# A change to a kernel

A Trainium2 kernel in raw Bass. Each change is traced through the code before it is run; then its result is given, and at the end why.

## The inputs

From the reference program:

~~~python
kernel_name = 'mk_conv_attn_hybrid_d2_conv_nchw256_a6ef21'
~~~

The reference program's inputs, by name, type and shape:

~~~text
x: float32 [4, 256, 64, 64]
L0_conv_Wq: float32 [256, 256]
L0_conv_bq: float32 [256]
L0_conv_Wk: float32 [256, 256]
L0_conv_bk: float32 [256]
L0_conv_Wv: float32 [256, 256]
L0_conv_bv: float32 [256]
L0_conv_Wo: float32 [256, 256]
L0_conv_bo: float32 [256]
L1_attn_Wp: float32 [128, 256]
L1_attn_bp: float32 [128]
L1_attn_Wg: float32 [1, 128]
L1_ffn_router_w: float32 [8, 256]
L1_ffn_w1: float32 [8, 256, 256]
L1_ffn_b1: float32 [8, 256]
L1_ffn_w2: float32 [8, 256, 256]
L1_ffn_b2: float32 [8, 256]
~~~

## The kernel

This version passes the check below. Parts that the changes do not touch are left out, as marked.

~~~python
import concourse.bass as bass
from concourse import mybir
from contextlib import ExitStack
LAG = {"N": -2, "A": -1, "V": -1, "B": 0, "C": 1, "D": 2, "E": 3, "S": 3}
EVERY = {}
def stage_runs(stage, at, blocks):
    return 0 <= at < blocks and at % EVERY.get(stage, 1) == 0
def stage_count(stage, at, blocks):
    return -(-min(max(at, 0), blocks) // EVERY.get(stage, 1))
class Iteration:
    def __init__(self, base, off, blocks):
        self.base, self.off, self.blocks = base, off, blocks
    def runs(self, stage):
        if self.base is not None:
            return True
        return stage_runs(stage, self.off - LAG[stage], self.blocks)
    def block(self, stage):
        at = self.off - LAG[stage]
        return at if self.base is None else self.base * 2 + at
    def pair(self, stage, back=0):
        at = (self.off - LAG[stage] - back) // 2
        return at if self.base is None else self.base + at
    def parity(self, stage):
        return (self.off - LAG[stage]) % 2
    def before(self):
        return Iteration(self.base, self.off - 1, self.blocks)
    def after(self):
        return Iteration(self.base, self.off + 1, self.blocks)
class Signal:
    def __init__(self, sem, order):
        self.sem, self.order = sem, order.split()
# ... lines 32 to 48 left out
    def wait(self, eng, it, event):
        if it.runs(event[0]):
            eng.wait_ge(self.sem, self.count(it, event))
    def wait_before(self, eng, it, event):
        n = self.count(it, event) - 1
        if it.base is not None or n > 0:
            eng.wait_ge(self.sem, n)
def hybrid(nc, x, wqT, wkT, wvT, wo, bq, bk, bv, bo, wpT, bp, wg, rwT, w1, b1, w2, b2, out):
# ... lines 57 to 59 left out
    i32 = mybir.dt.int32
# ... lines 61 to 63 left out
    AX = mybir.AxisListType
    P = 128
    NI, C, H, W = x.shape
    CC = C // P
    HW = H * W
    NT = NI * HW
    ROWS = 8
    BT = ROWS * W
    KT = BT // P
    IB = H // ROWS
    NB = NI * IB
    PW = W + 2
# ... lines 76 to 79 left out
    A = wpT.shape[1]
    E = rwT.shape[1]
    WIN = 64
    SCALE = float(C) ** -0.5
# ... lines 84 to 91 stand in the diff
    ov = out.rearrange("i (c p) h w -> p c i (h w)", p=P)
    ctx = ExitStack()
    with ctx:
        def sb(name, shape, dt=f32):
            return ctx.enter_context(nc.sbuf_tensor(name, shape, dt))
        def sem(name):
# ... lines 98 to 107 stand in the diff
        earlier = sb("earlier", [P, P], bf16)
# ... lines 109 to 114 stand in the diff
        rw_s = sb("rw_s", [P, CC, E])
# ... lines 116 to 134 left out
        blank = sb("blank", [P, 1, C])
        b1_all = sb("b1_all", [P, E, CC])
        places = sb("places", [P, NB * KT])
        XROWS = 3
        raw = sb("raw", [P, XROWS, CC, BT + 2 * W])
        expert_f = sb("expert_f", [P, NJ])
# ... lines 141 to 148 stand in the diff
        s_bank = [ctx.enter_context(nc.psum_tensor(f"s_bank{i}", [P, 512], f32)) for i in range(2)]
        t_bank = ctx.enter_context(nc.psum_tensor("t_bank", [P, 512], f32))
        o_bank = ctx.enter_context(nc.psum_tensor("o_bank", [P, 512], f32))
        prep = ExitStack()
        def pb(name, shape, dt=f32):
            return prep.enter_context(nc.sbuf_tensor(name, shape, dt))
# ... lines 155 to 176 left out
        pool_const = sem("pool_const")
# ... lines 178 to 236 left out
        with nc.Block() as block:
            @block.sync
            def _(eng):
                for dst, src in ((wq_s, wqT), (wk_s, wkT), (wv_s, wvT), (wo_s, wo), (wp_s, wpT), (rw_s, rwT)):
                    eng.dma_start(dst[:, :, :], src.rearrange("(c p) n -> p c n", p=P)).then_inc(w_in, 16)
                for dst, src in ((bq_s, bq), (bk_s, bk), (bv_s, bv), (bo_s, bo)):
                    eng.dma_start(dst[:, :, :], src.unsqueeze(2)).then_inc(w_in, 16)
                eng.dma_start(bp_s[:, :], bp).then_inc(w_in, 16)
                eng.dma_start(wg_s[:, :], wg).then_inc(w_in, 16)
                for i in range(XR):
                    eng.dma_start(xs[:, i, :, :], xv[:, :, i // IB, i % IB * BT:(i % IB + 1) * BT])\
                       .then_inc(x_seen[i], 16)
                load_rows(eng, 0)
                for i in range(EARLY):
                    eng.wait_ge(x_done[i], 1)
                    eng.dma_start(xs[:, i, :, :], xv[:, :, 1, i * BT:(i + 1) * BT]).then_inc(x_seen[i], 16)
                for blk in range(1, XROWS):
                    load_rows(eng, blk)
            @block.gpsimd
            def _(eng):
                done = 0
                eng.memset(ident[:, :], 0.0).then_inc(pool_const, 1)
# ... lines 259 to 262 left out
                eng.wait_ge(pool_const, done)
# ... lines 264 to 269 stand in the diff
                eng.memset(onesb[:, :], 1.0).then_inc(pool_const, 1)
# ... lines 271 to 275 left out
                eng.iota(expert_ids[:, :], pattern=[[1, E]], base=0, channel_multiplier=0,
# ... lines 277 to 283 stand in the diff
                eng.iota(base0[:, 0, :], pattern=[[1, E]], base=0, channel_multiplier=0,
                         allow_small_or_imprecise_dtypes=True).then_inc(pool_const, 1)
                done += 1
                eng.wait_ge(pool_const, done)
                eng.affine_select(out=ident[:, :], in_=ident[:, :], compare_op=ALU.not_equal, fill=1.0,
                                  base=0, pattern=[[-1, P]], channel_multiplier=1).then_inc(pool_const, 1)
# ... lines 290 to 342 left out
            def _(eng):
# ... lines 344 to 349 left out
                for c in range(CC):
                    cs = slice(c * P, c * P + P)
                    product(m_bank[c], slice(0, C), lambda d: wq_s[:, d, cs], lambda d: wk_s[:, d, :])
                    product(m_bank[c], slice(C, C + 1), lambda d: wk_s[:, d, cs], lambda d: bq_s[:, d, :])
                    product(m_bank[c], slice(C + 1, C + 2), lambda d: wq_s[:, d, cs], lambda d: bk_s[:, d, :])
# ... lines 355 to 361 stand in the diff
            def _(eng):
                eng.wait_ge(w_in, 16 * 12)
                eng.wait_ge(kept, 1)
                eng.wait_ge(fold, 1)
                for c in range(CC):
                    eng.activation(wqk[:, c, :], m_bank[c][:, 0:C], ACT.Copy, scale=-SCALE)
                    eng.activation(r_bias[:, c, :], m_bank[c][:, C:C + 1], ACT.Copy, scale=-SCALE)
                    eng.activation(wvo[:, c, C:C + 1], m_bank[c][:, C + 1:C + 2], ACT.Copy, scale=-SCALE)
                    eng.activation(wvo[:, c, 0:C], m_bank[2 + c][:, 0:C], ACT.Copy)
                    eng.activation(o_bias[:, c, :], m_bank[2 + c][:, C:C + 1], ACT.Identity, bias=bo_s[:, c, :])
                eng.activation(q_const[:, :], s_bank[0][:, 0:1], ACT.Copy, scale=-SCALE).then_inc(folded, 1)
                eng.wait_ge(folded, 1)
                for two, whole in ((wqk2, wqk), (wvo2, wvo)):
                    last = eng.activation(two[:, 0, :, :], whole[:, :, :], ACT.Copy)
                last.then_inc(folded, 1)
            @block.vector
            def _(eng):
                for c in range(CC):
                    last = eng.memset(wvo[:, c, C + 1:C + 2], 0.0)
# ... lines 381 to 387 stand in the diff
                eng.tensor_copy(far2[:, REAL:REAL + 4], far[:, :, 0])
# ... lines 389 to 409 left out
        def lb(name, shape, dt=f32):
            return loop1.enter_context(nc.sbuf_tensor(name, shape, dt))
# ... lines 412 to 425 left out
        TT = 4
        tt = lb("tt", [P, TT, KT, C])
# ... lines 428 to 435 left out
        xn1T = lb("xn1T", [P, CC, BT])
        pT = lb("pT", [P, BT])
        eg = lb("eg", [P, KT])
# ... lines 439 to 448 stand in the diff
# ... lines 449 to 451 left out
# ... lines 452 to 457 stand in the diff
        upto = normed[:, 0, NJ * E:NJ * E + E * E].rearrange("p (a b) -> p a b", b=E)
        ends = lb("ends", [P, E])
        past = normed[:, 0, 0:NJ * E].rearrange("p (a b) -> p a b", b=E)
# ... lines 461 to 473 stand in the diff
        w_late = sem("w_late")
        tails = sem("tails")
        spares = sem("spares")
        blanked = sem("blanked")
        zeroed = sem("zeroed")
        tailed = sem("tailed")
        jiota = sem("jiota")
# ... lines 481 to 484 left out
        orders = [" ".join(j for j in JOBS if bank_of[j] == i) for i in range(4)]
# ... lines 486 to 505 left out
# ... lines 506 to 513 stand in the diff
        sum_out = [sem(f"sum_out{i}") for i in range(TT)]
        scattered = [sem(f"scattered{i}") for i in range(2)]
        cleared = sem("cleared")
        def alone(eng, *waits):
            for s, v in waits:
                eng.wait_ge(s, v)
            eng.sem_inc(passed, 1)
# ... lines 521 to 530 left out
        def column(ap, at):
            return ap[:, at:at + 1] if isinstance(at, int) else ap[:, bass.ds(at, 1)]
        flat = "p a b -> p (a b)"
# ... lines 534 to 542 left out
        def lower_parts(eng, e):
            eng.wait_ge(split_h, e + 1)
            eng.tensor_tensor(w1l[:, e, :, :], w1_s[:, e, :, :].bitcast(f32), w1h[:, e, :, :].bitcast(f32),
# ... lines 546 to 555 stand in the diff
                          blanks[e * BT:(e + 1) * BT, :].rearrange("(p k) c -> p (k c)", k=KT)).then_inc(tails, 16)
        with nc.Block() as block:
            @block.sync
            def _(eng):
                eng.wait_ge(prepared, 1)
                def body(it):
# ... lines 562 to 580 left out
# ... lines 581 to 597 stand in the diff
                eng.wait_ge(blanked, 32 * E)
                for e in range(E // 2):
                    fill_tail(eng, e)
                for i in range(TT):
                    eng.wait_ge(sum_out[i], 16 * (NB // TT))
# ... lines 603 to 795 left out
            def _(eng):
# ... lines 797 to 864 left out
                def gated_upper(it, k):
                    if k == 0:
                        gate_step.wait(eng, it, "Cg")
                        full[bank_of["Cwin0"]].wait(eng, it.before(), "Cwin0")
                    eng.activation(wx[:, it.parity("C"), 0, k, :], xn1[:, k, :], ACT.Copy, scale=gg[:, k:k + 1])\
                       .then_inc(wx_high.sem, 1)
                def x_biased(it):
                    par, slot = it.parity("A"), it.block("A") % XROWS
                    for cc in range(CC):
# ... lines 874 to 879 stand in the diff
                    for k in range(KT):
                        row = tt[:, blk % TT, k, :]
                        last = eng.activation(row, row, ACT.Identity, bias=sum_bias[:, k:k + 1], scale=sum_scale[:, k:k + 1])
                    last.then_inc(sum_ready.sem, 1)
                def body(it):
# ... lines 885 to 933 left out
                    if a:
# ... lines 935 to 940 stand in the diff
                        take_at(it, 3)
                    if it.off == NB:
                        eng.wait_ge(w_experts, 16 * 2 * CC)
                        s_full[1].wait(eng, it.before(), "BS3")
# ... lines 945 to 949 left out
# ... lines 950 to 957 stand in the diff
                eng.memset(xn1[:, :, :], 0.0).then_inc(cleared, 1)
                eng.memset(tail_id[:, :, :, :], 0.0).then_inc(zeroed, 1)
                eng.memset(blank[:, :, :], 0.0).then_inc(zeroed, 1)
# ... lines 961 to 966 left out
                def done(sgn, last):
                    last.then_inc(sgn.sem, 1)
# ... lines 969 to 1001 left out
                        last = eng.tensor_scalar(tn[:, pd, k, 0:C], tt[:, it.block("D") % TT, k, :], mv4[:, 1, k, 0:1],
                                                 rs[:, 1, k:k + 1], ALU.subtract, ALU.mult)
# ... lines 1004 to 1068 left out
                def best_of(it):
# ... lines 1070 to 1073 left out
                    if image_of(it, 5):
                        group_variance(eng, image_of(it, 5), m_bank[i])
# ... lines 1076 to 1089 stand in the diff
                    for j in range(2):
# ... lines 1091 to 1098 left out
                    step(it, route, "Ewhere", eng.tensor_tensor(where[:, :, :],
                                                  m_bank[i][:, 0:KT * E].rearrange("p (a b) -> p a b", b=E),
                                                  base[:, :, :].broadcast_to([P, KT, E]), ALU.add))
# ... lines 1102 to 1112 left out
                def sending(it):
# ... lines 1114 to 1116 left out
                    step(it, route, "Eprod", last)
# ... lines 1118 to 1124 stand in the diff
                def x_seen_blocks(it):
# ... lines 1126 to 1219 left out
                def follow(ins):
                    n[0] += 1
                    ins.then_inc(tables, 1)
                    eng.wait_ge(tables, n[0])
# ... lines 1224 to 1242 left out
                eng.reduce_sum(expert_f[:, :], past[:, :, :], AX.X)
# ... lines 1244 to 1287 stand in the diff
                                sent, bass.IndirectOffsetOnAxis(slot_s[:, par, j, k:k + 1], 0),
                                tn[:, par, k, :], None).then_inc(scattered[par], 16)
# ... lines 1290 to 1309 left out
                def body(it):
                    n, a, c, d, s = (it.runs(x) for x in "NACDS")
                    if n:
                        halo_rows(it)
                    if d:
                        power(it, 1)
                    if c:
                        power(it, 0)
                    for i in range(2):
                        at_ = it.off + 4 - i
# ... lines 1320 to 1325 stand in the diff
                for i in range(2):
# ... lines 1327 to 1345 stand in the diff
        hh = eb("hh", [P, 2, CC, BT], f32r)
        hl = eb("hl", [P, 2, CC, BT], f32r)
        yy = eb("yy", [P, YB, KT, C])
# ... lines 1349 to 1355 stand in the diff
        h_full = [sig(f"h_full{i}", f"Hf{i}") for i in range(2)]
        hid_ready = [sig(f"hid_ready{i}", f"Hg{i}") for i in range(2)]
        hh_ready = [sig(f"hh_ready{i}", f"Hh{i}") for i in range(2)]
        hl_ready = [sig(f"hl_ready{i}", f"Hl{i}") for i in range(2)]
# ... lines 1360 to 1367 stand in the diff
        def tiles_loop(eng, n, body):
            for off in range(-3, n + 2):
                body(Iteration(None, off, n))
# ... lines 1371 to 1373 left out
        def rows_of(dram, row):
            return dram[bass.ds(row, BT), :].rearrange("(p k) c -> p (k c)", k=KT)
# ... lines 1376 to 1382 stand in the diff
                        slot = it.block("L") % XIN
                        row = entry(eng, row_i, it.block("L"), ROOM - BT)
                        user = it.before().before()
                        if user.runs("X"):
                            alone(eng, (dest_ready.sem, dest_ready.count(user, "Xd")))
                        xT_full[0].wait(eng, user, "Xt0")
                        xT_full[1].wait(eng, user, "Xt1")
                        eng.dma_start(xin[:, slot, :, :].rearrange(flat), rows_of(sent, row))\
                           .then_inc(rows_in[slot], 16)
                    if it.off == 0:
# ... lines 1393 to 1412 stand in the diff
            @block.tensor
            def _(eng):
# ... lines 1415 to 1455 left out
                def body(it):
                    h, y, x_ = it.runs("H"), it.runs("Y"), it.runs("X")
                    if h:
                        first(it, 0)
                        first(it, 1)
                    if x_:
                        turn(it)
                    if y:
                        e = entry(eng, expert_i, it.block("Y"), E - 1)
                        second(it, 0, e)
                        second(it, 1, e)
                tiles_loop(eng, NJ, body)
            @block.scalar
            def _(eng):
                eng.wait_ge(split, E)
                def body(it):
# ... lines 1472 to 1495 left out
                    if it.runs("H"):
                        for f in range(CC):
# ... lines 1498 to 1520 stand in the diff
                            eng.tensor_tensor(xl[:, par, c, :], xT_bank[c][:, :], xh[:, par, c, :].bitcast(f32),
                                              ALU.subtract).then_inc(xl_ready[c].sem, 1)
# ... lines 1523 to 1525 left out
                            eng.tensor_tensor(hl[:, it.parity("H"), f, :], hid[:, f, :],
                                              hh[:, it.parity("H"), f, :].bitcast(f32),
                                              ALU.subtract).then_inc(hl_ready[f].sem, 1)
                    if it.runs("Y"):
# ... lines 1530 to 1535 left out
                        for half in range(2):
                            y_full[half].wait(eng, it, f"Yf{half}")
                            eng.tensor_tensor(yy[:, slot, 2 * half:2 * half + 2, :],
# ... lines 1539 to 1637 stand in the diff
# ... lines 1638 to 1662 left out
~~~

## The check

Each version is built for the chip and then run in the instruction-level simulator with its race detector on. The run must end, and the outputs must be finite and agree with the reference within bounds. A version can fail by a data race, a semaphore race, a deadlock, NaN or inf, wrong values, a read of memory that it has not written, or a refusal by the build. The simulator fills memory that was never written with NaN and refuses most reads of bytes that still belong to an earlier tile.

## Change 1, to the kernel above

~~~diff
--- before.py
+++ after.py
@@ -84,8 +84,7 @@
     EPS, TOKEN_EPS = 1e-5, 1e-5
     FAR = 1e30
     CAP = NT + BT
-    NJ = 2 * NT // BT + E
-    NJ += NJ % 2
+    NJ = 2 * NT // BT + E - 1
     SPARE = NJ - 2 * NT // BT
     ROOM = E * CAP + SPARE * BT
     xv = x.rearrange("i (c p) h w -> p c i (h w)", p=P)
@@ -98,10 +97,12 @@
             return ctx.enter_context(nc.semaphore(name))
         def sig(name, order):
             return Signal(sem(name), order)
-        residual_v = nc.dram_tensor("residual", [NB, P, KT * C], f32).ap()
-        sent = nc.dram_tensor("sent", [ROOM, C + 2], f32).ap()
-        blanks = nc.dram_tensor("blanks", [E * BT, C + 2], f32).ap()
-        answers = nc.dram_tensor("answers", [2 * NT + 2 * (E + SPARE) * BT, C], f32).ap()
+        CR = C + 4
+        sums = nc.dram_tensor("sums", [NT + BT, C], f32).ap()
+        def sums_of(blk):
+            return sums[bass.ds(blk * BT, BT), :].rearrange("(p k) c -> p (k c)", k=KT)
+        sent = nc.dram_tensor("sent", [ROOM, CR], f32).ap()
+        blanks = nc.dram_tensor("blanks", [E * BT, CR], f32).ap()
         ident = sb("ident", [P, P])
         group = sb("group", [P, P])
         onesb = sb("onesb", [P, P], bf16)
@@ -109,6 +110,7 @@
         far2 = sb("far2", [P, NBR])
         edge = sb("edge", [P, 1])
         halves = sb("halves", [P, 2, 4])
+        wholes = sb("wholes", [P, 1, 4])
         expert_ids = sb("expert_ids", [P, E])
         wqk2 = sb("wqk2", [P, 2, CC, C], f32r)
         wvo2 = sb("wvo2", [P, 2, CC, C + 2], f32r)
@@ -141,8 +143,8 @@
         expert_i = sb("expert_i", [P, NJ], i32)
         row_i = sb("row_i", [P, NJ], i32)
         tail_i = sb("tail_i", [P, E], i32)
-        tail_id = sb("tail_id", [P, E + SPARE, KT, 2])
-        mix = sb("mix", [P, NB * KT, 2])
+        tail_id = sb("tail_id", [P, 1, KT, CR - C])
+        turn_i = sb("turn_i", [P, NJ - 1], i32)
         base = sb("base", [P, 1, E])
         base0 = sb("base0", [P, 1, E])
         m_bank = [ctx.enter_context(nc.psum_tensor(f"m_bank{i}", [P, 512], f32)) for i in range(4)]
@@ -264,6 +266,9 @@
                 eng.memset(halves[:, :, :], -0.5).then_inc(pool_const, 1)
                 done += 1
                 eng.wait_ge(pool_const, done)
+                eng.memset(wholes[:, :, :], -1.0).then_inc(pool_const, 1)
+                done += 1
+                eng.wait_ge(pool_const, done)
                 eng.memset(ones[:, :], 1.0).then_inc(pool_const, 1)
                 done += 1
                 eng.wait_ge(pool_const, done)
@@ -277,7 +282,7 @@
                          allow_small_or_imprecise_dtypes=True).then_inc(pool_const, 1)
                 done += 1
                 eng.wait_ge(pool_const, done)
-                eng.iota(places[:, :], pattern=[[2 * BT, NB], [2, KT]], base=0, channel_multiplier=2 * KT,
+                eng.iota(places[:, :], pattern=[[BT, NB], [1, KT]], base=0, channel_multiplier=KT,
                          allow_small_or_imprecise_dtypes=True).then_inc(pool_const, 1)
                 done += 1
                 eng.wait_ge(pool_const, done)
@@ -355,7 +360,7 @@
                     product(m_bank[2 + c], slice(0, C), lambda d: wv_s[:, d, cs], lambda d: wo_s[:, d, :])
                     product(m_bank[2 + c], slice(C, C + 1), lambda d: wo_s[:, d, cs], lambda d: bv_s[:, d, :])
                 product(s_bank[0], slice(0, 1), lambda d: bqb[:, d, :], lambda d: bk_s[:, d, :]).then_inc(fold, 1)
-                eng.wait_ge(pool_const, 22)
+                eng.wait_ge(pool_const, 23)
                 for n in range(2):
                     group_product(eng, 0, n, s_bank[1]).then_inc(g_sum, 1)
             @block.scalar
@@ -381,7 +386,7 @@
                 last.then_inc(kept, 1)
                 eng.wait_ge(w_in, 16 * 12)
                 eng.tensor_copy(bqb[:, :, :], bq_s[:, :, :].broadcast_to([P, CC, P])).then_inc(dve_const, 1)
-                eng.wait_ge(pool_const, 22)
+                eng.wait_ge(pool_const, 23)
                 eng.tensor_copy(band_cur[:, :], cur_s[:, :])
                 eng.tensor_copy(band_prev[:, :], prev_s[:, :])
                 eng.tensor_copy(far2[:, 0:REAL].rearrange("p (a b) -> p a b", b=W), far[:, :, 1:W + 1])
@@ -439,10 +444,14 @@
         gg = lb("gg", [P, KT])
         wx = lb("wx", [P, 2, 2, KT, C + 2], f32r)
         wden = lb("wden", [P, KT])
-        tn = lb("tn", [P, 2, KT, C + 2])
+        tn = lb("tn", [P, 2, KT, CR])
         tnT = lb("tnT", [P, CC, BT])
         logit = lb("logit", [P, KT, E])
-        best = lb("best", [P, NB * KT, 8])
+        best = lb("best", [P, KT, 8])
+        fall = lb("fall", [P, KT])
+        fell = lb("fell", [P, 2, KT])
+        less = lb("less", [P, KT])
+        more = lb("more", [P, KT])
         besti = lb("besti", [P, KT, 8], u32)
         idf = lb("idf", [P, KT, 2])
         hot = lb("hot", [P, 2, KT, E])
@@ -452,6 +461,10 @@
         slotf = lb("slotf", [P, 2, KT])
         slot_s = lb("slot_s", [P, 2, 2, KT], i32)
         jvec = lb("jvec", [P, NJ])
+        YB = 3
+        TURNS = -(-NJ // YB)
+        so_far = lb("so_far", [P, TURNS * YB])
+        same = lb("same", [P, NJ - 1])
         count = lb("count", [P, E])
         counti = lb("counti", [P, E], i32)
         tiles_of = lb("tiles_of", [P, E])
@@ -461,13 +474,6 @@
         hop = lb("hop", [P, E])
         hops = normed[:, 1, 0:NJ * E].rearrange("p (a b) -> p a b", b=E)
         row_f = lb("row_f", [P, NJ])
-        NR = NB * KT
-        fall = tnT[:, :, :].rearrange("p a b -> p (a b)")[:, 0:NR * 8].rearrange("p (r e) -> p r e", e=8)
-        spare_f = xn1T[:, :, :].rearrange("p a b -> p (a b)")
-        zsum = spare_f[:, 0:NR].rearrange("p (r e) -> p r e", e=1)
-        psum2 = spare_f[:, NR:2 * NR].rearrange("p (r e) -> p r e", e=1)
-        p12 = spare_f[:, 2 * NR:4 * NR].rearrange("p (r e) -> p r e", e=2)
-        sharing = sem("sharing")
         tables = sem("tables")
         split = sem("split")
         split_h = sem("split_h")
@@ -506,8 +512,10 @@
         band_ready = sig("band_ready", "Nbl")
         wden_ready = sig("wden_ready", tiles("Cwd"))
         sum_ready = sig("sum_ready", "DR")
-        route = sig("route", "Ewhere Ebase Eprod Eslotf Esl Dbest Dbesti Didf Dhot DM "
+        route = sig("route", "Ewhere Ebase Eprod Eslotf Esl Dbest Dbesti Dfall Didf Dhot DM "
                              "")
+        share = sig("share", "De")
+        tailed_rows = sig("tailed_rows", "Em Ep Es")
         main_ready = sig("main_ready", "Nmain")
         halo_ready = sig("halo_ready", "Nhalo")
         xb_ready = sig("xb_ready", "Axb")
@@ -546,10 +554,10 @@
                               ALU.subtract)
             eng.tensor_tensor(w2l[:, e, :, :], w2_s[:, e, :, :].bitcast(f32), w2h[:, e, :, :].bitcast(f32),
                               ALU.subtract).then_inc(split, 1)
-        def blank_rows(eng, rows, number, landed):
+        def blank_rows(eng, rows, landed):
             to = rows.rearrange("(p k) c -> p k c", k=KT)
             eng.dma_start(to[:, :, 0:C], blank[:, :, :].broadcast_to([P, KT, C])).then_inc(landed, 16)
-            eng.dma_start(to[:, :, C:C + 2], tail_id[:, number, :, :]).then_inc(landed, 16)
+            eng.dma_start(to[:, :, C:CR], tail_id[:, 0, :, :]).then_inc(landed, 16)
         def fill_tail(eng, e):
             row = eng.value_load(tail_i[0:1, e:e + 1], min_val=0, max_val=E * CAP)
             eng.dma_start(sent[bass.ds(row, BT), :].rearrange("(p k) c -> p (k c)", k=KT),
@@ -581,17 +589,19 @@
                     if it.base is None and it.off == 3:
                         eng.wait_ge(zeroed, 2)
                         eng.wait_ge(tailed, 1)
+                        eng.dma_start(sums[NT:NT + BT, :].rearrange("(p k) c -> p k c", k=KT),
+                                      blank[:, :, :].broadcast_to([P, KT, C])).then_inc(spares, 16)
                     e = it.off - 3
                     if 0 <= e < E:
-                        blank_rows(eng, blanks[e * BT:(e + 1) * BT, :], e, blanked)
+                        blank_rows(eng, blanks[e * BT:(e + 1) * BT, :], blanked)
                     if 0 <= e - E < SPARE:
                         at_ = E * CAP + (e - E) * BT
-                        blank_rows(eng, sent[at_:at_ + BT, :], e, spares)
+                        blank_rows(eng, sent[at_:at_ + BT, :], spares)
                     prior = it.before()
                     if prior.runs("D"):
                         blk = prior.block("D")
                         sum_ready.wait(eng, prior, "DR")
-                        eng.dma_start(residual_v[bass.ds(blk, 1), :, :], tt[:, blk % TT, :, :].rearrange(flat))\
+                        eng.dma_start(sums_of(blk), tt[:, blk % TT, :, :].rearrange(flat))\
                            .then_inc(sum_out[blk % TT], 16)
                 iterations(eng, body)
                 eng.wait_ge(tables, 1)
@@ -874,6 +884,10 @@
                         last = eng.activation(xb[:, par, cc, :], raw[:, slot, cc, W:W + BT], ACT.Identity,
                                               bias=o_bias[:, cc, :])
                     last.then_inc(xb_ready.sem, 1)
+                def fallen(it):
+                    route.wait(eng, it, "Dfall")
+                    tailed_rows.wait(eng, it.before(), "Em")
+                    eng.activation(fell[:, it.parity("D"), :], fall[:, :], ACT.Exp).then_inc(share.sem, 1)
                 def summed(it):
                     blk = it.block("D")
                     ln2_step.wait(eng, it, "Dss")
@@ -935,6 +949,8 @@
                         value_taken(it, 4)
                     if b:
                         expo(it, 3)
+                    if d:
+                        fallen(it)
                     if a:
                         value_taken(it, 3)
                     if b:
@@ -950,8 +966,6 @@
                 eng.wait_ge(blanked, 32 * E)
                 for e in range(E // 2, E):
                     fill_tail(eng, e)
-                eng.wait_ge(sharing, 1)
-                eng.activation(fall[:, :, :], fall[:, :, :], ACT.Exp).then_inc(sharing, 1)
             @block.vector
             def _(eng):
                 eng.wait_ge(prepared, 1)
@@ -1076,14 +1090,15 @@
                     eng.tensor_copy(logit[:, :, :].rearrange(flat), m_bank[i][:, 0:KT * E])\
                        .then_inc(taken[i].sem, 1)
                     alone(eng, (taken[i].sem, taken[i].count(it, "Drouter")))
-                    at_ = it.block("D") * KT
                     for k in range(KT):
-                        last = eng.max(best[:, at_ + k, :], logit[:, k, :])
+                        last = eng.max(best[:, k, :], logit[:, k, :])
                     last.then_inc(route.sem, 1)
                     alone(eng, (route.sem, route.count(it, "Dbest")))
                     for k in range(KT):
-                        last = eng.max_index(besti[:, k, :], best[:, at_ + k, :], logit[:, k, :])
+                        last = eng.max_index(besti[:, k, :], best[:, k, :], logit[:, k, :])
                     done(route, last)
+                    share.wait(eng, it.before(), "De")
+                    done(route, eng.tensor_tensor(fall[:, :], best[:, :, 1], best[:, :, 0], ALU.subtract))
                 def choices(it):
                     route.wait(eng, it, "Dbesti")
                     step(it, route, "Didf", eng.tensor_copy(idf[:, :, :], besti[:, :, 0:2]))
@@ -1118,7 +1133,6 @@
                     done(route, eng.reduce_sum(slotf[:, :, :], prod[:, :, :, :], AX.X))
                     if blk >= 2:
                         eng.wait_ge(scattered[pe], it.pair("E") * (32 * KT))
-                    eng.tensor_copy(tn[:, pe, :, C], places[:, bass.ds(blk * KT, KT)])
                     eng.tensor_copy(tn[:, pe, :, C + 1], idf[:, :, 0])
                     route.wait(eng, it, "Eslotf")
                     done(route, eng.tensor_copy(slot_s[:, pe, :, :], slotf[:, :, :]))
@@ -1244,44 +1258,44 @@
                 follow(eng.reduce_sum(row_f[:, :], hops[:, :, :], AX.X))
                 follow(eng.scalar_tensor_tensor(row_f[:, :], jvec[:, :], float(BT), row_f[:, :], ALU.mult, ALU.add))
                 follow(eng.tensor_scalar(expert_f[:, :], expert_f[:, :], float(E - 1), None, ALU.min))
+                eng.wait_ge(jiota, 2)
+                follow(eng.tensor_tensor(same[:, :], expert_f[:, 1:NJ], expert_f[:, 0:NJ - 1], ALU.is_equal))
+                eng.scalar_tensor_tensor(turn_i[:, :], same[:, :], -16.0 * KT, so_far[:, 0:NJ - 1], ALU.mult, ALU.add)
                 eng.tensor_copy(expert_i[:, :], expert_f[:, :])
                 follow(eng.tensor_copy(row_i[:, :], row_f[:, :]))
-                eng.tensor_tensor(fall[:, :, :], best[:, :, :], best[:, :, 0:1].broadcast_to([P, NR, 8]), ALU.subtract)\
-                   .then_inc(sharing, 1)
                 for e in range(2, E):
                     lower_parts(eng, e)
-                eng.wait_ge(sharing, 2)
-                eng.reduce_sum(zsum[:, :, 0], fall[:, :, :], AX.X).then_inc(sharing, 1)
-                eng.wait_ge(sharing, 3)
-                eng.reciprocal(zsum[:, :, :], zsum[:, :, :]).then_inc(sharing, 1)
-                eng.wait_ge(sharing, 4)
-                eng.tensor_tensor(p12[:, :, :], fall[:, :, 0:2], zsum[:, :, :].broadcast_to([P, NR, 2]), ALU.mult)\
-                   .then_inc(sharing, 1)
-                eng.wait_ge(sharing, 5)
-                eng.tensor_tensor(psum2[:, :, :], p12[:, :, 0:1], p12[:, :, 1:2], ALU.add).then_inc(sharing, 1)
-                eng.wait_ge(sharing, 6)
-                eng.tensor_scalar(psum2[:, :, :], psum2[:, :, :], 1e-12, None, ALU.max).then_inc(sharing, 1)
-                eng.wait_ge(sharing, 7)
-                eng.reciprocal(psum2[:, :, :], psum2[:, :, :]).then_inc(sharing, 1)
-                eng.wait_ge(sharing, 8)
-                eng.tensor_tensor(mix[:, :, :], p12[:, :, :], psum2[:, :, :].broadcast_to([P, NR, 2]), ALU.mult)
             @block.gpsimd
             def _(eng):
                 eng.wait_ge(prepared, 1)
                 eng.wait_ge(cleared, 5)
                 eng.iota(jvec[:, :], pattern=[[1, NJ]], base=0, channel_multiplier=0,
                          allow_small_or_imprecise_dtypes=True).then_inc(jiota, 1)
+                eng.iota(so_far[:, :], pattern=[[16 * KT, TURNS], [0, YB]], base=16 * KT, channel_multiplier=0,
+                         allow_small_or_imprecise_dtypes=True).then_inc(jiota, 1)
                 eng.wait_ge(zeroed, 2)
-                eng.iota(tail_id[:, :, :, 0], pattern=[[2 * BT, E + SPARE], [2, KT]], base=2 * NT,
-                         channel_multiplier=2 * KT, allow_small_or_imprecise_dtypes=True).then_inc(tailed, 1)
+                eng.iota(tail_id[:, :, :, 0], pattern=[[1, KT]], base=NT,
+                         channel_multiplier=KT, allow_small_or_imprecise_dtypes=True).then_inc(tailed, 1)
                 def power(it, n):
                     ln = (ln1_step, ln2_step)[n]
                     ln.wait(eng, it, ("Cve1", "Dve2")[n])
                     eng.tensor_tensor(rs[:, n, :], ve[:, n, :], halves[:, 0, 0:KT], ALU.pow).then_inc(root.sem, 1)
+                def row_tails(it):
+                    pe, blk = it.parity("E"), it.block("E")
+                    share.wait(eng, it.before(), "De")
+                    if blk >= 2:
+                        eng.wait_ge(scattered[pe], it.pair("E") * (32 * KT))
+                    eng.tensor_copy(tn[:, pe, :, C], places[:, blk * KT:blk * KT + KT])
+                    eng.tensor_scalar(less[:, :], fell[:, pe, :], 1.0, -1.0, ALU.mult, ALU.add)
+                    eng.tensor_scalar(more[:, :], fell[:, pe, :], 1.0, 1.0, ALU.mult, ALU.add).then_inc(tailed_rows.sem, 1)
+                    tailed_rows.wait(eng, it, "Em")
+                    eng.tensor_tensor(tn[:, pe, :, C + 2], more[:, :], wholes[:, 0, 0:KT], ALU.pow).then_inc(tailed_rows.sem, 1)
+                    tailed_rows.wait(eng, it, "Ep")
+                    eng.tensor_tensor(tn[:, pe, :, C + 3], less[:, :], tn[:, pe, :, C + 2], ALU.mult).then_inc(tailed_rows.sem, 1)
                 def send(it, k0, k1):
                     par = it.parity("S")
                     if k0 == 0:
-                        alone(eng, (route.sem, route.count(it, "Esl")))
+                        alone(eng, (route.sem, route.count(it, "Esl")), (tailed_rows.sem, tailed_rows.count(it, "Es")))
                     for k in range(k0, k1):
                         for j in range(2):
                             eng.indirect_dma_start(
@@ -1320,6 +1334,7 @@
                         if at_ % IB == 0 and 0 < at_ // IB < NI:
                             group_root(eng, at_ // IB, i)
                     if s:
+                        row_tails(it)
                         send(it, 0, KT // 2)
                         send(it, KT // 2, KT)
                 iterations(eng, body)
@@ -1327,19 +1342,15 @@
                     eng.wait_ge(scattered[i], 32 * KT * (NB // 2))
         loop1.close()
         b2_in = sem("b2_in")
-        late = ExitStack()
-        RES = 3
-        res = late.enter_context(nc.sbuf_tensor("res", [P, RES, KT, C], f32))
-        res_in = [sem(f"res_in{i}") for i in range(RES)]
         loop2 = ExitStack()
         def eb(name, shape, dt=f32):
             return loop2.enter_context(nc.sbuf_tensor(name, shape, dt))
         b2_all = eb("b2_all", [P, E, C])
         XIN = 3
-        YB = 3
-        xin = eb("xin", [P, XIN, KT, C + 2])
-        dest = eb("dest", [P, 4, KT])
-        dest_i = eb("dest_i", [P, YB, KT], i32)
+        xin = eb("xin", [P, XIN, KT, CR])
+        RING = 8
+        dest_i = eb("dest_i", [P, RING, KT], i32)
+        pick = eb("pick", [P, RING, KT])
         xh = eb("xh", [P, 2, CC, BT], f32r)
         xl = eb("xl", [P, 2, CC, BT], f32r)
         hid = eb("hid", [P, CC, BT])
@@ -1349,7 +1360,7 @@
         w1hs = eb("w1hs", [P, 2, CC, C], f32r)
         w1ls = eb("w1ls", [P, 2, CC, C], f32r)
         b1s = eb("b1s", [P, 2, CC])
-        LAG.update(L=-3, X=-2, H=0, Y=1)
+        LAG.update(L=-3, X=-2, H=0, Y=1, Z=2)
         xT_full = [sig(f"xT_full{i}", f"Xt{i}") for i in range(2)]
         xh_ready = [sig(f"xh_ready{i}", f"Xh{i}") for i in range(2)]
         xl_ready = [sig(f"xl_ready{i}", f"Xl{i}") for i in range(2)]
@@ -1360,8 +1371,9 @@
         y_full = [sig(f"y_full{i}", f"Yf{i}") for i in range(2)]
         y_taken = [sig(f"y_taken{i}", f"Yt{i}") for i in range(2)]
         w_ready = sig("w_ready", "Hw")
-        dest_ready = sig("dest_ready", "Xd")
-        dest_int = sig("dest_int", "Yd")
+        dest_ready = sig("dest_ready", "Xp Xd")
+        scaled_d = sig("scaled_d", "Ys")
+        scaled_a = sig("scaled_a", "Zs")
         rows_in = [sem(f"rows_in{i}") for i in range(XIN)]
         rows_out = [sem(f"rows_out{i}") for i in range(YB)]
         xT_bank, h_bank, y_bank = m_bank[0:2], m_bank[2:4], s_bank
@@ -1376,7 +1388,7 @@
         with nc.Block() as block:
             @block.sync
             def _(eng):
-                eng.wait_ge(spares, 32 * SPARE)
+                eng.wait_ge(spares, 32 * SPARE + 16)
                 eng.wait_ge(tails, 16 * E)
                 def body(it):
                     if it.runs("L"):
@@ -1393,20 +1405,25 @@
                         eng.dma_start(b2_all[:, :, :].rearrange("p e c -> p (e c)"),
                                       b2.rearrange("e c -> (e c)").partition_broadcast(P)).then_inc(b2_in, 16)
                 tiles_loop(eng, NJ, body)
-                for blk in range(RES):
-                    eng.dma_start(res[:, blk, :, :].rearrange(flat), residual_v[blk:blk + 1, :, :])\
-                       .then_inc(res_in[blk], 16)
             @block.gpsimd
             def _(eng):
                 def body(it):
-                    if it.runs("Y"):
-                        slot = it.block("Y") % YB
-                        alone(eng, (dest_int.sem, dest_int.count(it, "Yd")),
-                              *((y.sem, y.count(it, f"Yt{i}")) for i, y in enumerate(y_taken)))
+                    if it.runs("Z"):
+                        at_ = it.block("Z")
+                        slot = at_ % YB
+                        if at_ > 0:
+                            if at_ <= YB:
+                                eng.wait_ge(rows_out[(at_ - 1) % YB], 16 * KT)
+                            else:
+                                turn = eng.value_load(turn_i[0:1, at_ - 1:at_], min_val=16 * KT, max_val=16 * KT * TURNS)
+                                eng.wait_ge(rows_out[(at_ - 1) % YB], turn)
+                        if at_ > 1:
+                            eng.wait_ge(rows_out[(at_ - 2) % YB], ((at_ - 2) // YB + 1) * 16 * KT)
+                        alone(eng, (scaled_d.sem, scaled_d.count(it.before(), "Ys")), (scaled_a.sem, scaled_a.count(it, "Zs")))
                         for k in range(KT):
                             eng.indirect_dma_start(
-                                answers, bass.IndirectOffsetOnAxis(dest_i[:, slot, k:k + 1], 0),
-                                yy[:, slot, k, :], None).then_inc(rows_out[slot], 16)
+                                sums, bass.IndirectOffsetOnAxis(dest_i[:, at_ % RING, k:k + 1], 0),
+                                yy[:, slot, k, :], None, compute_op=ALU.add).then_inc(rows_out[slot], 16)
                 tiles_loop(eng, NJ, body)
                 for i in range(YB):
                     eng.wait_ge(rows_out[i], 16 * KT * ((NJ - i + YB - 1) // YB))
@@ -1498,23 +1515,26 @@
                             hid_ready[f].wait(eng, it, f"Hg{f}")
                             eng.activation(hh[:, it.parity("H"), f, :], hid[:, f, :], ACT.Copy)\
                                .then_inc(hh_ready[f].sem, 1)
+                    if it.runs("Z"):
+                        slot, at_ = it.block("Z") % YB, it.block("Z") % RING
+                        y_taken[1].wait(eng, it.before(), "Yt1")
+                        for k in range(2, KT):
+                            last = eng.activation(yy[:, slot, k, :], yy[:, slot, k, :], ACT.Copy, scale=pick[:, at_, k:k + 1])
+                        last.then_inc(scaled_a.sem, 1)
                 tiles_loop(eng, NJ, body)
             @block.vector
             def _(eng):
                 def body(it):
-                    if it.runs("Y"):
-                        slot = it.block("Y") % YB
-                        if it.block("Y") >= YB:
-                            eng.wait_ge(rows_out[slot], it.block("Y") // YB * 16 * KT)
-                        dest_ready.wait(eng, it.before().before().before(), "Xd")
-                        eng.tensor_copy(dest_i[:, slot, :], dest[:, it.block("Y") % 4, :]).then_inc(dest_int.sem, 1)
                     if it.runs("X"):
                         par, at_ = it.parity("X"), it.block("X")
                         slot = at_ % XIN
                         eng.wait_ge(rows_in[slot], at_ // XIN * 16 + 16)
-                        dest_int.wait(eng, it.before(), "Yd")
-                        eng.scalar_tensor_tensor(dest[:, at_ % 4, :], xin[:, slot, :, C + 1], column(expert_f, at_),
-                                                 xin[:, slot, :, C], ALU.not_equal, ALU.add)\
+                        eng.scalar_tensor_tensor(pick[:, at_ % RING, :], xin[:, slot, :, C + 1], column(expert_f, at_),
+                                                 xin[:, slot, :, C + 3], ALU.not_equal, ALU.mult)\
+                           .then_inc(dest_ready.sem, 1)
+                        eng.tensor_copy(dest_i[:, at_ % RING, :], xin[:, slot, :, C])
+                        dest_ready.wait(eng, it, "Xp")
+                        eng.tensor_tensor(pick[:, at_ % RING, :], pick[:, at_ % RING, :], xin[:, slot, :, C + 2], ALU.add)\
                            .then_inc(dest_ready.sem, 1)
                         for c in range(CC):
                             xh_ready[c].wait(eng, it, f"Xh{c}")
@@ -1539,99 +1559,78 @@
                                               y_bank[half][:, :].rearrange("p (k c) -> p k c", k=2),
                                               b2_all[:, bass.ds(e, 1), :].broadcast_to([P, 2, C]),
                                               ALU.add).then_inc(y_taken[half].sem, 1)
+                        y_taken[0].wait(eng, it, "Yt0")
+                        for k in range(2):
+                            last = eng.tensor_scalar(yy[:, slot, k, :], yy[:, slot, k, :],
+                                                     pick[:, it.block("Y") % RING, k:k + 1], None, ALU.mult)
+                        last.then_inc(scaled_d.sem, 1)
                 tiles_loop(eng, NJ, body)
         loop2.close()
-        LAG.update(G=-2, K=0)
+        LAG.update(K=0)
         loop3 = ExitStack()
         def cb(name, shape, dt=f32):
             return loop3.enter_context(nc.sbuf_tensor(name, shape, dt))
-        share = cb("share", [P, KT, 2])
-        got = cb("got", [P, RES, KT, 2, C])
-        part = cb("part", [P, KT, C])
-        tot = cb("tot", [P, 2, KT, C])
-        fin = cb("fin", [P, 2, CC, BT])
-        part_ready = sig("part_ready", "Kp")
-        tot_ready = sig("tot_ready", "Kt")
-        share_ready = sig("share_ready", "Ks")
+        GOT, FIN = 6, 4
+        got = cb("got", [P, GOT, KT, C])
+        fin = cb("fin", [P, FIN, CC, BT])
         f_full = [sig(f"f_full{i}", f"Kf{i}") for i in range(2)]
         f_taken = [sig(f"f_taken{i}", f"Kk{i}") for i in range(2)]
-        got_in = [sem(f"got_in{i}") for i in range(RES)]
-        fin_out = [sem(f"fin_out{i}") for i in range(2)]
+        got_in = [sem(f"got_in{i}") for i in range(GOT)]
+        fin_out = [sem(f"fin_out{i}") for i in range(FIN)]
+        def turned_bank(it, c):
+            return m_bank[it.parity("K") * CC + c]
         with nc.Block() as block:
             @block.sync
             def _(eng):
                 def body(it):
-                    if it.runs("G"):
-                        at_ = it.block("G")
-                        slot = at_ % RES
-                        if it.before().runs("K"):
-                            alone(eng, (part_ready.sem, part_ready.count(it.before(), "Kp")),
-                                  (tot_ready.sem, tot_ready.count(it.before(), "Kt")))
-                        eng.dma_start(got[:, slot, :, :, :].rearrange("p k j c -> p (k j c)"),
-                                      answers[bass.ds(at_ * (2 * BT), 2 * BT), :].rearrange(
-                                          "(p n) c -> p (n c)", p=P)).then_inc(got_in[slot], 16)
-                        if at_ >= RES:
-                            eng.dma_start(res[:, slot, :, :].rearrange(flat),
-                                          residual_v[bass.ds(at_, 1), :, :]).then_inc(res_in[slot], 16)
+                    if it.runs("K"):
+                        blk = it.block("K")
+                        if blk >= GOT:
+                            user = Iteration(None, blk - GOT, NB)
+                            alone(eng, (f_full[0].sem, f_full[0].count(user, "Kf0")),
+                                  (f_full[1].sem, f_full[1].count(user, "Kf1")))
+                        eng.dma_start(got[:, blk % GOT, :, :].rearrange(flat), sums_of(blk)).then_inc(got_in[blk % GOT], 16)
+                tiles_loop(eng, NB, body)
+            @block.tensor
+            def _(eng):
+                def body(it):
+                    if it.runs("K"):
+                        blk = it.block("K")
+                        eng.wait_ge(got_in[blk % GOT], blk // GOT * 16 + 16)
+                        for c in range(CC):
+                            f_taken[c].wait(eng, it.before().before(), f"Kk{c}")
+                            for k in range(KT):
+                                last = eng.transpose(turned_bank(it, c)[:, k * P:(k + 1) * P],
+                                                     got[:, blk % GOT, k, c * P:(c + 1) * P], ident[:, :])
+                            last.then_inc(f_full[c].sem, 1)
                 tiles_loop(eng, NB, body)
             @block.vector
             def _(eng):
                 def body(it):
                     if it.runs("K"):
-                        par, at_, slot = it.parity("K"), it.block("K") * KT, it.block("K") % RES
-                        tot_ready.wait(eng, it.before(), "Kt")
-                        share_ready.wait(eng, it.before(), "Ks")
-                        eng.tensor_copy(share[:, :, :], mix[:, bass.ds(at_, KT), :]).then_inc(share_ready.sem, 1)
-                        share_ready.wait(eng, it, "Ks")
-                        eng.wait_ge(res_in[slot], it.block("K") // RES * 16 + 16)
-                        eng.wait_ge(got_in[slot], it.block("K") // RES * 16 + 16)
-                        for k in range(KT):
-                            last = eng.scalar_tensor_tensor(part[:, k, :], got[:, slot, k, 0, :],
-                                                            share[:, k, 0:1], res[:, slot, k, :],
-                                                            ALU.mult, ALU.add)
-                        last.then_inc(part_ready.sem, 1)
-                        part_ready.wait(eng, it, "Kp")
-                        for i in range(CC):
-                            f_full[i].wait(eng, it.before(), f"Kf{i}")
-                        for k in range(KT):
-                            last = eng.scalar_tensor_tensor(tot[:, par, k, :], got[:, slot, k, 1, :],
-                                                            share[:, k, 1:2], part[:, k, :],
-                                                            ALU.mult, ALU.add)
-                        last.then_inc(tot_ready.sem, 1)
+                        blk = it.block("K")
+                        if blk >= FIN:
+                            eng.wait_ge(fin_out[blk % FIN], blk // FIN * 16)
+                        f_full[1].wait(eng, it, "Kf1")
+                        eng.tensor_copy(fin[:, blk % FIN, 1, :], turned_bank(it, 1)[:, :]).then_inc(f_taken[1].sem, 1)
                 tiles_loop(eng, NB, body)
-            @block.tensor
+            @block.scalar
             def _(eng):
                 def body(it):
                     if it.runs("K"):
-                        par = it.parity("K")
-                        tot_ready.wait(eng, it, "Kt")
-                        for c in range(CC):
-                            f_taken[c].wait_before(eng, it, f"Kk{c}")
-                            for k in range(KT):
-                                last = eng.transpose(m_bank[c][:, k * P:(k + 1) * P],
-                                                     tot[:, par, k, c * P:(c + 1) * P], ident[:, :])
-                            last.then_inc(f_full[c].sem, 1)
-                tiles_loop(eng, NB, body)
-            @block.scalar
-            def _(eng):
-                def body(it):
-                    if it.runs("K"):
-                        par = it.parity("K")
-                        if it.base is not None or it.block("K") >= 2:
-                            eng.wait_ge(fin_out[par], it.pair("K") * 16)
-                        for c in range(CC):
-                            f_full[c].wait(eng, it, f"Kf{c}")
-                            eng.activation(fin[:, par, c, :], m_bank[c][:, :], ACT.Copy).then_inc(f_taken[c].sem, 1)
                         blk = it.block("K")
+                        if blk >= FIN:
+                            eng.wait_ge(fin_out[blk % FIN], blk // FIN * 16)
+                        f_full[0].wait(eng, it, "Kf0")
+                        eng.activation(fin[:, blk % FIN, 0, :], turned_bank(it, 0)[:, :], ACT.Copy).then_inc(f_taken[0].sem, 1)
                         for i in range(CC):
                             f_taken[i].wait(eng, it, f"Kk{i}")
                         dst = ov[:, :, bass.ds(blk // IB, 1), bass.ds(blk % IB * BT, BT)]
-                        eng.dma_start(dst, fin[:, par, :, :]).then_inc(fin_out[par], 16)
+                        eng.dma_start(dst, fin[:, blk % FIN, :, :]).then_inc(fin_out[blk % FIN], 16)
                 tiles_loop(eng, NB, body)
-                for i in range(2):
-                    eng.wait_ge(fin_out[i], 16 * (NB // 2))
+                for i in range(FIN):
+                    eng.wait_ge(fin_out[i], 16 * (NB // FIN))
         loop3.close()
-        late.close()
 _INS = ["x", "wqT", "wkT", "wvT", "wo", "bq", "bk", "bv", "bo", "wpT", "bp", "wg", "rwT", "w1", "b1", "w2", "b2"]
 def kernel(x, L0_conv_Wq, L0_conv_bq, L0_conv_Wk, L0_conv_bk, L0_conv_Wv, L0_conv_bv, L0_conv_Wo, L0_conv_bo,
            L1_attn_Wp, L1_attn_bp, L1_attn_Wg, L1_ffn_router_w, L1_ffn_w1, L1_ffn_b1, L1_ffn_w2, L1_ffn_b2):
~~~

### Trace

1. Hunks in order.
 - `NJ` loses its rounding and becomes `2*NT//BT + E - 1`.
 - `residual_v` and `answers` merge into `sums` (`NT + BT` rows); the row width of `sent` and `blanks` becomes `CR = C + 4`.
 - `wholes` is new, `tail_id` keeps one set of numbers, `turn_i` replaces `mix`.
 - One more gpsimd constant, `pool_const` waits 22 to 23, and `places` gets steps BT, 1, KT.
 - Loop 1: `tn` widens, `best` shrinks, and `fall`, `fell`, `less`, `more`, `so_far`, `same` arrive with signals `share` and `tailed_rows`. The softmax tail on `sharing` goes.
 - `blank_rows` loses its number, and the sync queue blanks `sums[NT:]`.
 - Scalar gets `fallen`; gpsimd gets `row_tails`.
 - Loop 2: `dest_i` and `pick` rings of 8, stage Z, accumulating scatters, and a removed vector block that held a `rows_out` wait.
 - Loop 3: `got` of 6, `fin` of 4, four banks for the transposes.

2. Is the smaller `NJ` enough? The counts sum to 2*NT, a multiple of BT. The roundings add at most E-1 tiles, so used tiles lie between 2NT/BT and 2NT/BT+E-1. `SPARE` is E-1, which covers all unused tiles.

3. Constants. The memset of `wholes` increments `pool_const` once and `done` once, so 22+1 = 23. Only gpsimd reads `wholes`, long after. The `so_far` iota increments `jiota` to 2, and the vector waits for 2 before reading it.

4. Share arithmetic. `fall` = second minus first and `fell` = e. `more` = 1+e, column C+2 = 1/(1+e), column C+3 = (e-1)/(1+e). In loop 2, `pick` = (top id != expert)*C3 + C2, so it is 1/(1+e) for the first choice and e/(1+e) for the second. The base of `ALU.pow` is above 1, so it stays finite. A blank row has C+2 = C+3 = 0 and gives 0.

5. Loop 1 ordering. For block 5, D is at off 7 and E at off 8; `fell` parity is 1 in both. `fallen` at off 7 waits `Em` of off 6, which is E block 3, the previous reader of parity 1. `row_tails` at off 8 waits `De` of off 7, block 5. The next `fall` waits `De` of the previous iteration. `Dfall` follows `Dbesti` in both issue and signal order. `send` waits `Es` as well as `Esl`, so columns C, C+2 and C+3 are complete. Could `fallen` block a scalar step that `best_of` needs? The body order that decides is left out; the printed waits form no cycle.

6. Data map. `places` = blk*BT + p*KT + k, and `sums_of` splits rows as `(p k)`, so `tt[p,k]` and the scatter agree. `sums[NT:]` is blanked from `blank` after `zeroed` and counted in `spares`; the later wait is 32*SPARE+16, which matches. The sum stores are awaited at the end of loop 1.

7. Loop 2, vector. `Xp` is waited before `pick` is read back, and `dest_i` is written before `Xd`. The row buffer `xin` is released by `Xd`, whose instruction reads C+2 last. The scalar scales k = 2, 3 after `Yt1`; the vector scales k = 0, 1 after `Yt0`. At Z, `count(it.before(), "Ys")` names Y block off-2, the same block as Z. The halves are disjoint.

8. The removed `rows_out` wait: who holds back the new write of `yy[slot]` for block b+3 until block b is scattered? The six lines at the head of the Y branch are left out, so this is not decided. `dest_i` has 8 slots; block b+8 is written at off b+6, behind whatever guards `yy` for block b+3.

9. `rows_out` counts. With KT = 4, a tile adds 64. At tile 1 the wait is 64 on slot 0. At tile 4, `turn_i[3]` is `so_far[3]` = 128 if the expert changes and 64 if not. At tile 5, tile 3 is awaited at (3//3+1)*64 = 128. Tile at_-2 is therefore always complete, so one semaphore never carries two tiles in flight, and the minimum for `value_load`, 64, holds.

10. Does skipping the wait for `same` keep the additions apart? Within one expert a token occurs once, so real rows differ. Blank rows name NT + p*KT + k, one common set of BT numbers. Previously `tail_id` had E+SPARE different sets.
 - A used expert has blanks only in its last tile, and a change of expert brings the full wait.
 - For a spare tile, `expert_f` counts the ends passed, which points to E. `follow(eng.tensor_scalar(expert_f, ..., float(E - 1), None, ALU.min))` makes it E-1, and only afterwards is `same` computed.
 - Between two spares, or between expert E-1's last tile and the first spare, `same` = 1, and `turn_i` drops by 64 to a count already reached.

11. Follow that pair. Spare tile j issues four accumulating scatters onto `sums[NT:NT+BT]`. Tile j+1 waits for j-1 in full but only the earlier count for j, then scatters onto the same rows. With a partial last tile of expert E-1, its blanks start at blank row 0 and meet the first spare's rows. Both read-modify-write the same DRAM bytes. The Trainium skill's DMA page states that two DMAs through the same engine or queue are unordered, and that an accumulate beside another access of its bytes needs the earlier semaphore. The scaling waits `scaled_d` and `scaled_a` order `yy`, not the two additions. Nothing printed orders the two additions. Their data is zero and the rows are never read into the output, so values stay right.

12. Is the collision reached? It takes two spares, or one spare and a partly filled last tile. Only a total rounding of E-1 tiles, the most there can be, leaves no spare; ordinary routing leaves several.

13. Loop 3. Blocks 0 and 2 share banks 0 and 1; the transposes wait for `f_taken` two iterations back. `got` slot reuse waits both `f_full` counts of block-6. `fin` reuse waits 16*(blk//4) on both writers, and the scalar waits both copies before the store. These close.

14. Weighing: arithmetic, counts, banks and finiteness hold. Undecided are the `yy` guard and the place of `fallen`, both behind unprinted lines. The printed fault is the unordered pair of accumulating scatters on the common blank rows, caused by `same` being taken after the clamp. A detector that follows the real rows should report it; one that is lenient towards indirect accumulates would let the version through with right values. The forecast is a data race, with moderate confidence.

Verdict before the run: it fails with a data race (chance of passing: 48 in 100).

### Result

The version failed with a data race.

~~~text
RaceCondition: Single-core race (core 0)
READ(sums) without proper synchronization with prior op WRITE(sums) that updates rows_out1 to 1472, but this READ only waited on rows_out1 >= 1408. Both are SDMA packets (numbered per (queue, engine) ring, over the whole run, in the order their producers registered them): prior is packet #527 on SWDGE queue 0 (qPoolDynamic) engine 1; current is packet #528 on SWDGE queue 0 (qPoolDynamic) engine 0: different SDMA engines of one queue, and nothing but a waited semaphore orders packets across engines. Remedy: wait the earlier DMA's semaphore before issuing the later one, or keep every packet of o [cut]
Prior Instruction I-19384 :  PL DMACopy out=[dt.float32@sums_set:[[256, 16896], [1, 256]]] in=[dt.float32@yy_set+1792:[[3072, 128], [1, 256]], dt.int32@dest_i_set+15:[[32, 128], [1, 1]], R[Pool_last_index_19382]] queue=qPoolDynamic mode=Copy oob_is_err=True cce_op=AluOpType.add single_packet=False ant_dge_precooked=False  update:S[rows_out1]+=16
Current Instruction I-19401 :  PL DMACopy out=[dt.float32@sums_set:[[256, 16896], [1, 256]]] in=[dt.float32@yy_set+2048:[[3072, 128], [1, 256]], dt.int32@dest_i_set+16:[[32, 128], [1, 1]], R[Pool_last_index_19399]] queue=qPoolDynamic mode=Copy oob_is_err=True cce_op=AluOpType.add single_packet=False ant_dge_precooked=False  update:S[rows_out2]+=16
~~~

## Trying a fix

Steps 10 and 11 found this fault: `rows_out1` 1472 is tile 67's full count, 23 times 64, and the wait for 1408 is that minus 64, so `same` was 1 for tile 68. `same` must be 0 before any spare, so the comparison has to see the unclamped successor.

~~~diff
--- before.py
+++ after.py
@@ -1258,7 +1258,8 @@
                 follow(eng.reduce_sum(row_f[:, :], hops[:, :, :], AX.X))
                 follow(eng.scalar_tensor_tensor(row_f[:, :], jvec[:, :], float(BT), row_f[:, :], ALU.mult, ALU.add))
+                follow(eng.scalar_tensor_tensor(same[:, :], expert_f[:, 0:NJ - 1], float(E - 1), expert_f[:, 1:NJ],
+                                                ALU.min, ALU.is_equal))
                 follow(eng.tensor_scalar(expert_f[:, :], expert_f[:, :], float(E - 1), None, ALU.min))
                 eng.wait_ge(jiota, 2)
-                follow(eng.tensor_tensor(same[:, :], expert_f[:, 1:NJ], expert_f[:, 0:NJ - 1], ALU.is_equal))
                 eng.scalar_tensor_tensor(turn_i[:, :], same[:, :], -16.0 * KT, so_far[:, 0:NJ - 1], ALU.mult, ALU.add)
                 eng.tensor_copy(expert_i[:, :], expert_f[:, :])
~~~

A spare's unclamped number is E, while its predecessor is at most E - 1 after `ALU.min`, so `same` is 0 and `turn_i` carries the full count. Pairs of used tiles compare as before. `follow` completes the read before the clamp overwrites `expert_f`. No space or semaphore total changes. Left are the assumption that spares count E ends, which rests on lines left out, and a fault in the last spares or loop 3 that the early stop hid. Chance of passing: 85 in 100.

The patched version passed the check.

The run confirms the cure: no unordered additions are reported, and the outputs agree; it was not run on a chip. That spare tiles count E rests on left-out lines; the pass supports it. "`same` must be 0 before any spare" is too strong: separate blank rows for neighbouring tiles would also serve. The patch gives up the shorter wait before every spare, even after a full last tile, and keeps it within an expert.

## Why change 1 failed

The message states that only a waited semaphore orders packets on different engines. The Trainium skill's DMA page states that an accumulate must wait for the semaphore of an earlier DMA on the same bytes. Before the change, `tail_id` held E+SPARE number sets, so blank rows had separate places, and the scatters into `answers` did not accumulate. By the code, these additions put zeros onto zeroed rows that loop 3 never reads, so a lost one would harm no output; not run on a chip.

The trace in hindsight. The forecast was right, by the true cause; steps 10 and 11 decided it. Step 10's account of `expert_f` for spares rests partly on left-out lines; the printed clamp to E-1 supports it, and so does the pass of the patched version, whose comparison relies on it. Step 12's claim about ordinary routing was a guess. The open doubts of steps 5 and 8, the place of `fallen` and the guard on `yy`, lie in code that the repair leaves alone, and the patched version passed; this settles them for the simulator only.

To carry over. When a wait between accumulating scatters is dropped on the ground that their rows differ, check padding and spare rows too: list the destination of each for every neighbouring pair that takes the shorter wait, clamped tiles included.
